# A change to a kernel

A Trainium2 kernel in raw Bass. Each change is traced through the code before it is run; then its result is given, and at the end why.

## The inputs

From the reference program:

~~~python
kernel_name = 'mk_seq_preln_d2_jaxref_r8_5db1d4'
~~~

The reference program's inputs, by name, type and shape:

~~~text
L0_attn_x: float32 [4, 512, 256]
L0_attn_Wq: float32 [256, 256]
L0_attn_bq: float32 [256]
L0_attn_Wkv: float32 [32, 256]
L0_attn_bkv: float32 [32]
L0_ffn_gate_w: float32 [2, 256]
L0_ffn_w_gate: float32 [2, 1024, 256]
L0_ffn_w_up: float32 [2, 1024, 256]
L0_ffn_w_down: float32 [2, 256, 1024]
L1_attn_W_xproj: float32 [48, 256]
L1_attn_W_dt: float32 [256, 32]
L1_attn_b_dt: float32 [256]
L1_attn_A_log: float32 [256, 8]
L1_attn_D_param: float32 [256]
L1_ffn_gate_w: float32 [64, 256]
L1_ffn_w_gate: float32 [64, 256, 176]
L1_ffn_w_up: float32 [64, 256, 176]
L1_ffn_w_down: float32 [64, 176, 256]
L1_ffn_sh_gate: float32 [352, 256]
L1_ffn_sh_up: float32 [352, 256]
L1_ffn_sh_down: float32 [256, 352]
~~~

## The kernel

This version passes the check below. Parts that the changes do not touch are left out, as marked.

~~~python
from contextlib import ExitStack
import concourse.bass as bass
from concourse import mybir
F32 = mybir.dt.float32
U32 = mybir.dt.uint32
I32 = mybir.dt.int32
ALU = mybir.AluOpType
ACT = mybir.ActivationFunctionType
AX = mybir.AxisListType.X
P = 128
B, L, D = 4, 512, 256
N = B * L
J = L // P
K = D // P
H, HD = 16, 16
QKV = D + 2 * HD
FF = 1024
HALF = FF // 512
S0 = J + 1
SLOTS = S0 * P
STEPS = S0 * HALF
NS = 8
# ... lines 23 to 29 stand in the diff
RING = 8
RING_IN_BIG = 5
ROW_RING = 8
FSH = 2 * F1
SH_ROWS = [128, 128, FSH - 256]
XW = D + E
ROWS = N + CAP
# ... lines 37 to 44 left out
ZS = len(LOG1P) + 1
# ... lines 46 to 49 left out
class Ring:
    def __init__(self, slots):
        self.slots, self.k, self.wide = slots, 0, False
    def next(self, uses=1):
        k = self.k
        self.free_at = k - (0 if self.wide else 1)
        self.wide = uses > 1
        self.k += uses
        return k % self.slots, k
    def so_far(self):
        return self.k
def wait_from_one(eng, sem, count):
    if not isinstance(count, int) or count > 0:
        eng.wait_ge(sem, count)
def wait_apart(eng, passed, *waits):
    for sem, value in waits:
        wait_from_one(eng, sem, value)
    if any(not isinstance(v, int) for _, v in waits):
        eng.sem_inc(passed, 1)
def build(nc, x, wq_t, bq, wkv_t, bkv, gate0, wg0_t, wu0_t, wd0_t, wx_t, wdt_t, b_dt, a_log, d_par,
          gate1_t, wg1, wu1, wd1, shg_t, shu_t, shd_t, out):
    with ExitStack() as ctx:
        def sb(name, shape, dt=F32):
            return ctx.enter_context(nc.sbuf_tensor(name, shape, dt))
        def ps(name):
            return ctx.enter_context(nc.psum_tensor(name, [P, 512], F32))
        def sem(name):
            return ctx.enter_context(nc.semaphore(name))
        x_res = sb("x_res", [P, B * J, D])
        ident = sb("ident", [P, P])
# ... lines 80 to 91 left out
        dn0 = big[:, 2 * K * 2 * FF:].rearrange("p (e c d) -> p e c d", e=2, c=8)
# ... lines 93 to 103 left out
            gu1.append(area[:, at_gu:at_dn].rearrange("p (a f) -> p a f", a=4))
            dn1.append(area[0:FC, at_dn:at_dn + 4 * D].rearrange("p (a d) -> p a d", a=4))
        w_x = sb("w_x", [P, K, R + 2 * NS])
# ... lines 107 to 113 stand in the diff
        ln_st = [sb(f"ln_st{i}", [P, J, 6]) for i in range(4)]
        ln_mv = [sb(f"ln_mv{i}", [P, J, 2]) for i in range(4)]
        ln_w = [sb(f"ln_w{i}", [P, 3, J]) for i in range(4)]
# ... lines 117 to 123 left out
        h0_t = act_buf[:, 1024:2048].rearrange("p (s f) -> p s f", s=2)
# ... lines 125 to 132 left out
        xs = in_front["xs"].rearrange("p (s d) -> p s d", s=S0)
        sig = sb("sig", [P, 2, 512])
        xf = sb("xf", [P, J, XW])
        back_t = sb("back_t", [P, K, J, P])
        y_fm = back_t[:].rearrange("p k j t -> p k (j t)")
        x_dbl = sb("x_dbl", [R + 2 * NS, L])
        bc = sb("bc", [P, 2 * NS, L])
        sp_z = sb("sp_z", [P, K, L])
# ... lines 141 to 153 stand in the diff
        top = sb("top", [P, J, 8])
# ... lines 155 to 162 stand in the diff
        at = [0]
        def carve(n):
            at[0] += n
            return area[:, at[0] - n:at[0]]
# ... lines 167 to 171 left out
        h1_t = carve(4 * P)[0:FC, :].rearrange("p (s c t) -> p s c t", s=2, c=2)
        yo = carve(2 * D).rearrange("p (s d) -> p s d", s=2)
        clear = carve(XW)
# ... lines 175 to 183 stand in the diff
        table = nc.dram_tensor("table", (ROWS, XW), F32).ap()
        odd_out = nc.dram_tensor("odd_out", (ROWS, D), F32).ap()
        x_loaded = [sem(f"x_loaded{b}") for b in range(B)]
        w_attn_loaded = sem("w_attn_loaded")
        w_ffn_loaded = sem("w_ffn_loaded")
        w_ssm_loaded = sem("w_ssm_loaded")
# ... lines 190 to 194 left out
        turn_filled = sem("turn_filled")
        turn_moved = sem("turn_moved")
        misc_filled = sem("misc_filled")
# ... lines 198 to 207 stand in the diff
        route_steps = sem("route_steps")
        route_exp = sem("route_exp")
        rows_sorted = sem("rows_sorted")
# ... lines 211 to 215 left out
        bc_stored = sem("bc_stored")
        bc_loaded = sem("bc_loaded")
        z_ready = sem("z_ready")
# ... lines 219 to 231 stand in the diff
        scores_copied = sem("scores_copied")
        top_steps = sem("top_steps")
        round_steps = sem("round_steps")
        table_stored = sem("table_stored")
        out_stored = sem("out_stored")
# ... lines 237 to 251 left out
        passed = {e: sem(f"passed_{e}") for e in ("sp", "pool", "pe", "dve")}
        order = [("F", "ffn_in"), ("B", "ssm_in"), ("R", "rounds", 0), ("A", "attn_in"), ("B", "ssm_proj"),
# ... lines 254 to 259 left out
                 ("F", "ffn", 7), ("A", "route_slots"), ("B", "ssm", 6),
                 ("F", "ffn", 8), ("B", "ssm", 7), ("F", "ffn", 9),
                 ("B", "ssm_skip"), ("R", "rounds", 1), ("B", "ssm_out"), ("F", "ffn_tail"), ("B", "gates_in"),
                 ("R", "rounds", 2), ("B", "gates"), ("B", "places"), ("B", "shared", 0), ("L", "rounds", 0),
                 ("F", "ffn_out"), ("A", "ffn_load"), ("B", "shared", 1), ("L", "rounds", 1), ("L", "rounds", 2),
                 ("L", "tables"), ("B", "shared", 2), ("N", "ssm_norm"), ("B", "shared_out")]
        order = [(*stage, 0)[0:3] for stage in order]
# ... lines 267 to 274 stand in the diff
        def run(eng, stages, skips=()):
            def turn_of(batch, sides):
                for side, name, s in order:
                    if side not in sides:
                        continue
                    for ring, uses, mine in skips:
                        if name not in mine and in_stage(uses, name, s):
                            ring.next(uses[name])
                    if name in stages:
                        stages[name](batch + AHEAD[side], s)
            batches = {"A": range(B), "F": range(B), "B": range(B), "R": range(B - 1), "L": [B - 1],
                       "N": range(B)}
            for turn_no in range(-2, B):
                turn_of(turn_no, [side for side in AHEAD if turn_no + AHEAD[side] in batches[side]])
# ... lines 289 to 299 left out
        def _(sp):
            _, misc, _, _ = rings()
            def row(v, n):
                return v.rearrange("(o n) -> o n", o=1).broadcast_to([P, n])
            xv = x.rearrange("(t p) d -> p t d", p=P)
            sp.dma_start(x_res[:, 0:J, :], xv[:, 0:J, :]).then_inc(x_loaded[0], 16)
            sp.dma_start(w_qkv[:, :, 0:D], wq_t.rearrange("(k p) n -> p k n", p=P)).then_inc(w_attn_loaded, 16)
            sp.dma_start(w_qkv[:, :, D:QKV], wkv_t.rearrange("(k p) n -> p k n", p=P)).then_inc(w_attn_loaded, 16)
            sp.dma_start(b_qkv[:, 0:D], row(bq, D)).then_inc(w_attn_loaded, 16)
            sp.dma_start(b_qkv[:, D:QKV], row(bkv, 2 * HD)).then_inc(w_attn_loaded, 16)
            sp.dma_start(g0_row[:].rearrange("p e d -> p (e d)"),
                         row(gate0.rearrange("e d -> (e d)"), 2 * D)).then_inc(w_attn_loaded, 16)
            for e in range(2):
# ... lines 313 to 315 left out
                sp.dma_start(dn0[:, e, :, :], wd0_t[e].rearrange("(c p) d -> p c d", p=P)).then_inc(w_ffn_loaded, 16)
            for b in range(1, B):
                sp.dma_start(x_res[:, b * J:(b + 1) * J, :], xv[:, b * J:(b + 1) * J, :]).then_inc(x_loaded[b], 16)
            sp.dma_start(a_col[:], a_log.rearrange("(k p) n -> p k n", p=P)).then_inc(w_ssm_loaded, 16)
# ... lines 320 to 326 stand in the diff
            sp.dma_start(w_shd[:, 0:2, :], shd_t[0:256, :].rearrange("(c p) d -> p c d", p=P)).then_inc(w_tail_loaded, 16)
            sp.dma_start(w_shd[0:SH_ROWS[2], 2, :], shd_t[256:FSH, :]).then_inc(w_tail_loaded, 16)
            def ffn_load(b, _):
                wait_apart(sp, passed["sp"], (rows_sorted, (b + 1) * 16 * J))
# ... lines 331 to 337 stand in the diff
                _, use = misc.next(1 + K)
                wait_apart(sp, passed["sp"], (misc_moved, use + 1))
                sp.dma_start(bc_dram, x_dbl[R:R + 2 * NS, :]).then_inc(bc_stored, 16)
                wait_apart(sp, passed["sp"], (bc_stored, (b + 1) * 16))
                wait_apart(sp, passed["sp"], (hc_ready, b * GROUPS))
                sp.dma_start(bc[:].rearrange("p n l -> p (n l)"),
                             bc_dram.rearrange("(o n) l -> o (n l)", o=1).broadcast_to([P, 2 * NS * L])
                             ).then_inc(bc_loaded, 16)
            def places(b, _):
                wait_apart(sp, passed["sp"], (scores_copied, b + 1))
                sp.dma_start(table[0:N, :].rearrange("(b j p) d -> p b j d", b=B, p=P)[:, b, :, :],
                             xf[:]).then_inc(table_stored, 16)
            def shared_out(b, _):
                _, use = misc.next(2)
                wait_apart(sp, passed["sp"], (misc_moved, use + 2))
                sp.dma_start(out[0:N, :].rearrange("(b j p) d -> p b j d", b=B, p=P)[:, b, :, :],
# ... lines 354 to 360 stand in the diff
                    wait_apart(sp, passed["sp"], (down1_filled, p - RING + 1))
                for g, w in ((0, wg1), (1, wu1)):
                    sp.dma_start(gu1[q % RING][:, :, g * F1:(g + 1) * F1],
# ... lines 364 to 371 left out
            run(sp, dict(ffn_load=ffn_load, ffn_out=ffn_out, ssm_proj=ssm_proj, places=places, shared_out=shared_out,
                         weights_ahead=weights_ahead),
                [(misc, MISCS, ("ssm_proj", "shared_out"))])
# ... lines 375 to 377 left out
            sp.wait_ge(out_stored, 16 * B)
            for added in rows_added:
                sp.wait_ge(added, 16 * PAIRS)
# ... lines 381 to 387 stand in the diff
            pool.wait_ge(pool_consts, 3)
            nc.gpsimd.affine_select(out=ident[:], in_=ident[:], compare_op=ALU.not_equal, fill=1.0, base=0,
# ... lines 390 to 392 left out
            for dst, pattern, base, mult in ((tok_local[:], [[P, J]], 0, 1),
# ... lines 394 to 399 left out
            pool.dma_start(sorted_dram.rearrange("(s p) d -> p s d", p=P),
                           clear[:, 0:D].unsqueeze(1).broadcast_to([P, S0, D])).then_inc(scratch_clear, 16)
            pool.dma_start(table[N:ROWS, :], clear[0:CAP, :]).then_inc(scratch_clear, 16)
            pool.dma_start(out[N:ROWS, :], clear[0:CAP, 0:D]).then_inc(scratch_clear, 16)
# ... lines 404 to 409 left out
            def route_slots(b, _):
                wait_apart(pool, passed["pool"], (ln_steps[1], (b + 1) * LN), (route_steps, (b + 1) * RT),
                           (sorted_loaded, b * 16))
                for j in range(J):
                    pool.indirect_dma_start(sorted_dram, bass.IndirectOffsetOnAxis(slot_new[:, j:j + 1], 0),
                                            xn_f[:, j, :], None).then_inc(rows_sorted, 16)
            def ffn_out(b, _):
                wait_apart(pool, passed["pool"], (slot_kept, (b + 1) * 2), (ys_stored, (b + 1) * 16))
# ... lines 418 to 449 stand in the diff
            def fetch(p):
                pool.indirect_dma_start(xg[p % ROW_RING], None, table,
                                        bass.IndirectOffsetOnAxis(idx_get[:, p:p + 1], 0)
                                        ).then_inc(xg_loaded[p % ROW_RING], 16)
            def tables(b, _):
                pool.wait_ge(ids_steps, 6)
# ... lines 456 to 463 stand in the diff
                for e in range(2):
                    wait_from_one(pool, rows_added[e], 16 * p)
                    pool.indirect_dma_start((out, odd_out)[e],
                                            bass.IndirectOffsetOnAxis(idx_add[:, 2 * p + e:2 * p + e + 1], 0),
                                            yo[e * CAP:(e + 1) * CAP, p % 2, :], None, compute_op=ALU.add
# ... lines 469 to 477 left out
        def _(pe):
            turn, misc, gu, _ = rings()
            expert_of, gu_use, h_use = {}, {}, {}
            def transposes(blocks, *ready):
                slot, use = turn.next()
                wait_apart(pe, passed["pe"], (turn_moved, use - 1), *ready)
                for col, rows, width, src in blocks:
                    mm = pe.transpose(turn_ps[slot][0:width, col:col + rows], src, ident[0:rows, 0:rows])
                mm.then_inc(turn_filled, 1)
            def turn_tiles(src, tiles):
# ... lines 488 to 490 left out
                pe.wait_ge(turn_moved, turn.so_far())
            def attn_turn(b, _):
# ... lines 493 to 497 left out
            def attn_qkv(b, _):
                for j in range(J):
                    _, use = misc.next()
                    wait_from_one(pe, misc_moved, use)
                    for k in range(K):
                        mm = pe.matmul(misc_ps[:, 0:QKV], xn_attn_t[:, k, j, :], w_qkv[:, k, :],
                                       start=(k == 0), stop=(k == K - 1))
                    mm.then_inc(misc_filled, 1)
            def route_slots(b, _):
                pe.wait_ge(route_steps, b * RT + RT_SEL)
                _, use = misc.next()
                wait_from_one(pe, misc_moved, use)
                pe.matmul(misc_ps[:, 0:J], before_me[:], rt[:, 6, 0:J], start=True, stop=True)
                pe.matmul(misc_ps[:, J:2 * J], ones[:], rt[:, 6, 0:J], start=True, stop=True).then_inc(misc_filled, 1)
            def ffn_in(b, _):
                if b == 0:
                    pe.wait_ge(w_ffn_loaded, 16 * 6)
                wait_apart(pe, passed["pe"], (route_steps, (b + 1) * RT))
# ... lines 516 to 519 left out
            def gate_up(b, s):
                j, half = s // HALF, s % HALF
                slot, use = gu.next()
                gu_use[s] = use
                wait_from_one(pe, gu_used, gu.free_at)
                for g, bank in ((0, gate_ps[slot]), (1, up_ps[slot])):
                    for k in range(K):
                        mm = pe.matmul(bank[:], xs_t[:, k, j, :],
                                       gu0[:, expert_of[j], k, g, half * 512:(half + 1) * 512],
                                       start=(k == 0), stop=(k == K - 1))
                mm.then_inc(gu_filled, 1)
            def turn_h(b, s):
# ... lines 532 to 558 stand in the diff
                turn_tiles(xf, J)
            def ssm_proj(b, _):
                _, use = misc.next()
                pe.wait_ge(misc_moved, use)
                for k in range(K):
                    mm = pe.matmul(misc_ps[0:R + 2 * NS, :], w_x[:, k, :], y_fm[:, k, :],
                                   start=(k == 0), stop=(k == K - 1))
                mm.then_inc(misc_filled, 1)
                for c in range(K):
                    _, use = misc.next()
# ... lines 569 to 576 stand in the diff
            def gates_in(b, _):
                pe.wait_ge(w_tail_loaded, 16 * 5)
                pe.wait_ge(ln_steps[3], (b + 1) * LN)
                turn_tiles(xf, J)
            def gates(b, _):
                _, use = misc.next()
                pe.wait_ge(misc_moved, use)
                for j in range(J):
                    for k in range(K):
                        mm = pe.matmul(misc_ps[:, j * E:(j + 1) * E], back_t[:, k, j, :], w_g1[:, k, :],
                                       start=(k == 0), stop=(k == K - 1))
                mm.then_inc(misc_filled, 1)
            def places(b, _):
                transposes([(j * P, P, E, marked[:, j, 0:E]) for j in range(J)], (top_steps, (b + 1) * TOP))
            def shared(b, m):
                rows = SH_ROWS[m]
                slot, use = gu.next(2 if m == 2 else 1)
                pe.wait_ge(gu_used, gu.free_at)
                for g, bank in ((0, gate_ps[slot]), (1, up_ps[slot])):
                    for k in range(K):
                        mm = pe.matmul(bank[0:rows, :], w_sh[:, k, g, m * P:m * P + rows], y_fm[:, k, :],
                                       start=(k == 0), stop=(k == K - 1))
                    if g == 1 or m == 2:
                        mm.then_inc(gu_filled, 1)
            def shared_out(b, _):
                pe.wait_ge(gu_used, gu.so_far())
                for j0 in range(0, J, 2):
                    _, use = misc.next()
                    pe.wait_ge(misc_moved, use)
                    for jj in range(2):
                        for m, rows in enumerate(SH_ROWS):
                            mm = pe.matmul(misc_ps[:, jj * D:(jj + 1) * D],
                                           hsh_t[0:rows, m, (j0 + jj) * P:(j0 + jj + 1) * P],
                                           w_shd[0:rows, m, :], start=(m == 0), stop=(m == 2))
                    mm.then_inc(misc_filled, 1)
            def tables(b, _):
                pe.wait_ge(ids_steps, 3)
# ... lines 614 to 621 stand in the diff
                for k in range(K):
                    mm = pe.transpose(turn_ps[0][:, k * P:(k + 1) * P], xg[slot][:, k * P:(k + 1) * P], ident[:])
                mm.then_inc(xg_turned, 1)
            def gate_up1(p, q, i):
# ... lines 626 to 628 left out
                for k in range(K):
                    for e in range(2):
                        mm = pe.matmul(gate_ps[q % 2][e * CAP:(e + 1) * CAP, 0:FSH],
                                       xg_t[:, q % 2, k, e * CAP:(e + 1) * CAP], gu1[q % RING][:, e * K + k, :],
                                       start=(k == 0), stop=(k == K - 1))
                mm.then_inc(gu1_filled, 1)
            def turn_h1(p, par):
                pe.wait_ge(h1_ready, p + 1)
                wait_from_one(pe, h1t_ready, p)
                for c in range(2):
                    mm = pe.transpose(turn_ps[1][0:FC, c * P:(c + 1) * P], h1[:, par, c * FC:(c + 1) * FC], ident[:])
                mm.then_inc(h1_turned, 1)
            def down1(p, slot):
# ... lines 642 to 644 left out
                for c in range(2):
                    for e in range(2):
                        mm = pe.matmul(y_ps[par][e * CAP:(e + 1) * CAP, 0:D],
                                       h1_t[:, par, c, e * CAP:(e + 1) * CAP], dn1[slot % RING][:, e * 2 + c, :],
                                       start=(c == 0), stop=(c == 1))
                mm.then_inc(down1_filled, 1)
# ... lines 651 to 664 left out
        def _(act):
            act.preload_act_table_set("exp_and_others")
            turn, misc, gu, _ = rings()
            def move_turned(out_ap, of_bank):
                slot, use = turn.next()
                act.wait_ge(turn_filled, use + 1)
                nc.scalar.copy(out_ap, of_bank(turn_ps[slot])).then_inc(turn_moved, 1)
# ... lines 672 to 676 left out
            def attn_turn(b, _):
# ... lines 678 to 684 left out
            def ffn_in(b, _):
                move_tiles(xs_t, S0)
            def half_tanh(rows, uses):
                slot, use = gu.next(uses)
                act.wait_ge(gu_filled, use + uses)
                wait_from_one(act, gu_used, gu.free_at)
                nc.scalar.activation(sig[0:rows, slot, :], gate_ps[slot][0:rows, :], ACT.Tanh, scale=0.5
                                     ).then_inc(tanh_ready, 1)
# ... lines 693 to 706 stand in the diff
            def ssm_in(b, _):
                if b == 0:
                    act.wait_ge(w_ssm_loaded, 16 * 5)
                    nc.scalar.activation(a_col[:], a_col[:], ACT.Exp).then_inc(a_ready, 1)
                move_tiles(back_t, J)
            def ssm_proj(b, _):
                _, use = misc.next(1 + K)
                act.wait_ge(misc_filled, use + 1)
                wait_from_one(act, bc_stored, b * 16)
                nc.scalar.copy(x_dbl[:], misc_ps[0:R + 2 * NS, :]).then_inc(misc_moved, 1)
            def ssm_exp(b, _):
                act.wait_ge(z_ready, (b + 1) * K)
                nc.scalar.activation(sp_e, sp_z[:], ACT.Abs).then_inc(sp_funcs, 1)
                act.wait_ge(sp_funcs, b * 2 + 1)
                nc.scalar.activation(sp_e, sp_e, ACT.Exp, scale=-1.0).then_inc(sp_funcs, 1)
            def ssm(b, g):
                c, n0 = g // (NS // GROUP), g % (NS // GROUP) * GROUP
                if n0 == 0:
                    act.wait_ge(z_steps, (b * K + c + 1) * ZS)
# ... lines 726 to 739 stand in the diff
                _, use = misc.next()
                act.wait_ge(misc_moved, use + 1)
                nc.scalar.activation(sc[:], sc[:], ACT.Exp).then_inc(gate_exp, 1)
            def places(b, _):
                wait_from_one(act, round_steps, b * RD)
                act.wait_ge(dve_consts, 4)
                move_turned(work[:, CAP:CAP + L], lambda bank: bank[0:E, :])
            def shared(b, m):
                half_tanh(SH_ROWS[m], 2 if m == 2 else 1)
            def tables(b, _):
# ... lines 750 to 758 stand in the diff
                               ).then_inc(xgt_ready, 1)
            def move_h1(p, par):
                act.wait_ge(h1_turned, p + 1)
                nc.scalar.copy(h1_t[:, par, :, :], turn_ps[1][0:FC, 0:2 * P].rearrange("p (c t) -> p c t", c=2)
# ... lines 763 to 776 left out
        def _(dve):
            turn, misc, gu, silu_ring = rings()
            tt, ts, stt = nc.vector.tensor_tensor, nc.vector.tensor_scalar, nc.vector.scalar_tensor_tensor
# ... lines 780 to 782 left out
            def norm(n, b, dst):
                s, w, mv = ln_steps[n], ln_w[n], ln_mv[n]
                for j in range(J):
                    nc.vector.bn_stats(ln_st[n][:, j, :], x_res[:, b * J + j, :]).then_inc(s, 1)
                wait_apart(dve, passed["dve"], (s, b * LN + J))
# ... lines 788 to 790 left out
                ts(w[:, 0, :], mv[:, :, 1], EPS, None, ALU.add).then_inc(s, 1)
                dve.wait_ge(s, b * LN + 2 * J + 1)
                v, t, r = (w[:, row, :] for row in range(3))
                ts(t.bitcast(I32), v.bitcast(I32), 1, None, ALU.logical_shift_right).then_inc(s, 1)
                dve.wait_ge(s, b * LN + 2 * J + 2)
                ts(r.bitcast(I32), t.bitcast(I32), -1.0, float(HALF_EXPONENT), ALU.mult, ALU.add).then_inc(s, 1)
                for step in range(NEWTON):
                    dve.wait_ge(s, b * LN + 2 * J + 3 + 3 * step)
                    tt(t, r, r, ALU.mult).then_inc(s, 1)
                    dve.wait_ge(s, b * LN + 2 * J + 4 + 3 * step)
                    stt(out=t, in0=t, scalar=-0.5, in1=v, op0=ALU.mult, op1=ALU.mult).then_inc(s, 1)
                    dve.wait_ge(s, b * LN + 2 * J + 5 + 3 * step)
                    stt(out=r, in0=t, scalar=1.5, in1=r, op0=ALU.add, op1=ALU.mult).then_inc(s, 1)
# ... lines 804 to 816 left out
            def attn_qkv(b, _):
# ... lines 818 to 839 left out
            def attn_add(b, _):
# ... lines 841 to 851 left out
                xb = x_res[:, bass.ds(b * J, J), :]
# ... lines 853 to 870 left out
            def route_slots(b, _):
# ... lines 872 to 881 left out
                dve.wait_ge(misc_filled, use + 1)
                nc.vector.tensor_copy(rt[:, 7, :], misc_ps[:, 0:2 * J]).then_inc(misc_moved, 1)
                dve.wait_ge(misc_moved, use + 1)
                nc.vector.tensor_tensor_scan(rt[:, 8, 0:J], ones[:, 0:J], rt[:, 7, J:2 * J], 0.0,
                                             ALU.mult, ALU.add).then_inc(s, 1)
                tt(rt[:, 9, 0:J], rt[:, 7, 0:J], rt[:, 7, J:2 * J], ALU.subtract).then_inc(s, 1)
                tt(rt[:, 10, 0:J], rt[:, 6, 0:J], last_slot[:], ALU.mult).then_inc(s, 1)
                dve.wait_ge(s, b * RT + 18)
                tt(rt[:, 11, 0:J], rt[:, 9, 0:J], rt[:, 8, 0:J], ALU.add).then_inc(s, 1)
                dve.wait_ge(s, b * RT + 19)
                tt(rt[:, 12, 0:J], tok_local[:], rt[:, 11, 0:J], ALU.subtract).then_inc(s, 1)
                dve.wait_ge(s, b * RT + 20)
                tt(slot_new[:], rt[:, 12, 0:J], rt[:, 10, 0:J], ALU.add).then_inc(s, 1)
                ts(rt_ex[:], tile_thr[:], rt[0:1, 8, J - 1:J], None, ALU.is_le).then_inc(s, 1)
            def silu(rows, dst, uses):
                slot, use = gu.next(uses)
# ... lines 898 to 904 left out
                for u in range(0, 512, w):
                    stt(out=dst[:, u:u + w], in0=s[:, u:u + w], scalar=0.5, in1=up_ps[slot][0:rows, u:u + w],
                        op0=ALU.mult, op1=ALU.mult).then_inc(gu_used, 1)
            def ffn_in(b, _):
# ... lines 909 to 912 left out
            def ffn(b, s):
                silu(P, h0[:, s % 2, :], 1)
            def ffn_out(b, _):
                dve.wait_ge(yt_loaded, (b + 1) * 16 * J)
                dve.wait_ge(slot_kept, (b + 1) * 2)
                for j in range(J):
                    xt = x_res[:, b * J + j, :]
                    stt(out=xt, in0=xs[:, j, :], scalar=slot_w[:, j:j + 1], in1=xt,
                        op0=ALU.mult, op1=ALU.add).then_inc(x_after_ffn, 1)
                wait_apart(dve, passed["dve"], (x_after_ffn, (b + 1) * J))
            def ssm_norm(b, _):
                wait_apart(dve, passed["dve"], (table_stored, b * 16))
                norm(2, b, xf)
# ... lines 926 to 931 stand in the diff
                    _, use = misc.next()
                    dve.wait_ge(misc_filled, use + 1)
                    ts(sp_z[:, c, :], misc_ps[:], bdt_col[:, c:c + 1], None, ALU.add).then_inc(misc_moved, 1)
                dve.wait_ge(misc_moved, use + 1)
                dve.sem_inc(z_ready, K)
            def ssm_delta(b, c):
                s, done = z_steps, (b * K + c) * ZS
                e, d = sp_e[:, c, :], delta[:, c, :]
                dve.wait_ge(sp_funcs, b * 2 + 2)
                ts(d, e, LOG1P[-1], None, ALU.mult).then_inc(s, 1)
                for k in range(len(LOG1P) - 2, -1, -1):
                    dve.wait_ge(s, done + len(LOG1P) - 1 - k)
                    stt(out=d, in0=d, scalar=LOG1P[k], in1=e, op0=ALU.add, op1=ALU.mult).then_inc(s, 1)
# ... lines 945 to 983 stand in the diff
                _, use = misc.next()
                s = gate_steps
                dve.wait_ge(misc_filled, use + 1)
                lg = misc_ps[:, 0:J * E].rearrange("p (j e) -> p j e", j=J)
                reduce(sc_s[:, 0, :], lg, AX, ALU.max).then_inc(s, 1)
                dve.wait_ge(s, b * GT + 1)
                tt(sc[:], lg, wide(sc_s[:, 0, :], E), ALU.subtract).then_inc(misc_moved, 1)
                dve.wait_ge(gate_exp, b + 1)
                reduce(sc_s[:, 1, :], sc[:], AX, ALU.add).then_inc(s, 1)
# ... lines 993 to 996 left out
                tt(sc66[:, :, 0:E], sc[:], wide(sc_s[:, 2, :], E), ALU.mult).then_inc(s, 1)
                wait_apart(dve, passed["dve"], (s, (b + 1) * GT))
            def places(b, _):
# ... lines 1000 to 1007 left out
                wait_apart(dve, passed["dve"], (s, b * TOP + J + 2))
# ... lines 1009 to 1012 left out
                stt(out=marked[:, :, 0:E], in0=marked[:, :, 0:E], scalar=-3.0,
                    in1=wide(tok_value[:, bass.ds(b * J, J)], E), op0=ALU.is_equal, op1=ALU.mult).then_inc(s, 1)
            values_turned = {}
            def rounds(b, m):
                s = round_steps
                if m == 0:
                    dve.wait_ge(turn_moved, values_turned[b])
# ... lines 1020 to 1026 left out
                if last == ROUNDS:
                    nc.vector.tensor_copy(work[:, 0:CAP], keep[:]).then_inc(s, 1)
                    dve.wait_ge(s, (b + 1) * RD)
            def shared(b, m):
                silu(SH_ROWS[m], hsh_t[0:SH_ROWS[m], m, :], 2 if m == 2 else 1)
            def shared_out(b, _):
                for j0 in range(0, J, 2):
                    _, use = misc.next()
                    dve.wait_ge(misc_filled, use + 1)
                    tt(o_sb[:, j0:j0 + 2, :], x_res[:, bass.ds(b * J + j0, 2), :],
                       misc_ps[:].rearrange("p (j d) -> p j d", j=2), ALU.add).then_inc(misc_moved, 1)
# ... lines 1038 to 1041 left out
            def tables(b, _):
# ... lines 1043 to 1048 left out
                turn.next()
                dve.wait_ge(turn_moved, turn.so_far())
                by_pair = ids_t.rearrange("p (n e) -> p n e", e=2)
                for e in range(2):
                    rows = slice(e * CAP, (e + 1) * CAP)
                    nc.vector.tensor_copy(idx_get[rows, :], by_pair[rows, :, e]).then_inc(ids_steps, 1)
# ... lines 1055 to 1064 stand in the diff
                for added in rows_added:
                    wait_from_one(dve, added, 16 * (p - 1))
                for e in range(2):
                    rows = slice(e * CAP, (e + 1) * CAP)
                    col = D + e + 2 * p
                    ts(yo[rows, par, :], y_ps[par][rows, 0:D], xg[slot][rows, bass.ds(col, 1)], None,
                       ALU.mult).then_inc(yo_halves, 1)
# ... lines 1072 to 1085 left out
def kernel(**inputs):
# ... lines 1087 to 1089 left out
    def arr(name, *axes):
        a = np.asarray(inputs[name])
        return np.ascontiguousarray(a.transpose(axes) if axes else a)
    arrays = {
        "x": arr("L0_attn_x").reshape(N, D),
        "wq_t": arr("L0_attn_Wq", 1, 0), "bq": arr("L0_attn_bq"),
        "wkv_t": arr("L0_attn_Wkv", 1, 0), "bkv": arr("L0_attn_bkv"),
        "gate0": arr("L0_ffn_gate_w"),
# ... lines 1098 to 1104 stand in the diff
        "shd_t": arr("L1_ffn_sh_down", 1, 0),
    }
    nc = bacc.Bacc("TRN2", target_bir_lowering=False, num_devices=1)
# ... lines 1108 to 1113 left out
~~~

## The check

Each version is built for the chip and then run in the instruction-level simulator with its race detector on. The run must end, and the outputs must be finite and agree with the reference within bounds. A version can fail by a data race, a semaphore race, a deadlock, NaN or inf, wrong values, a read of memory that it has not written, or a refusal by the build. The simulator fills memory that was never written with NaN and refuses most reads of bytes that still belong to an earlier tile. The race detector takes semaphore waits and drains, with what follows from them, as order. Queue order serves between TensorE's matmuls and transposes, except in the row-tile case below; on another engine it does not order a compute instruction's write after an earlier compute instruction's read, whatever the distance. It also counts as data races, when nothing orders them, two engines on one PSUM bank and 32-partition quadrant, reads included; two matmuls from different row tiles of one tiling mode into one bank and quadrant; and two Pool instructions in which different Q7 cores both read or both write the same 16 partitions, the cores being counted from each operand's start partition. A wait on an engine's compute instruction covers its earlier compute instructions. Most reads of SBUF or PSUM bytes last written under another tensor's name are refused, padding included.

## Change 1, to the kernel above

~~~diff
--- before.py
+++ after.py
@@ -23,7 +23,8 @@
 R = D // 8
 GROUP = 2
 GROUPS = K * NS // GROUP
-C_ON_VECTOR = (B - 2, B - 1)
+PER_CHUNK = GROUPS // K
+HS_RING = 3
 E, CAP, TOPK, F1 = 64, 64, 6, 176
 FC = F1 // 2
 PAIRS = E // 2
@@ -107,7 +108,8 @@
         w_dt = sb("w_dt", [R, D])
         bdt_col = sb("bdt_col", [P, K])
         a_col = sb("a_col", [P, K, NS])
-        d_row = sb("d_row", [P, D])
+        d_col = sb("d_col", [P, K])
+        d_diag = sb("d_diag", [P, K, P])
         w_g1 = sb("w_g1", [P, K, E])
         w_sh = sb("w_sh", [P, K, 2, FSH])
         w_shd = sb("w_shd", [P, 3, D])
@@ -141,13 +143,11 @@
         hsh_t = sb("hsh_t", [P, 3, L])
         sp_e = hsh_t[:, 0:K, :]
         io_buf = sb("io_buf", [P, J * D])
-        y_tok = io_buf[:].rearrange("p (j d) -> p j d", j=J)
-        o_sb = y_tok
-        q_buf = y_tok
+        o_sb = io_buf[:].rearrange("p (j d) -> p j d", j=J)
+        q_buf = o_sb
         delta = sb("delta", [P, K, L])
         d_a = sb("d_a", [P, 2, GROUP, L])
-        hs = sb("hs", [P, 2, GROUP, L])
-        y_half = sb("y_half", [P, L])
+        hs = sb("hs", [P, HS_RING, GROUP, L])
         sc = sb("sc", [P, J, E])
         sc66 = sb("sc66", [P, J, E + 2])
         sc_s = sb("sc_s", [P, 3, J])
@@ -155,8 +155,8 @@
         marked = sb("marked", [P, J, E + 2])
         work = sb("work", [CAP, CAP + L])
         keep = sb("keep", [CAP, CAP])
-        ids = sb("ids", [CAP, 2, CAP])
-        ids_z = sb("ids_z", [CAP, CAP])
+        ids = sp_z[0:CAP, 0, 0:2 * CAP].rearrange("e (a s) -> e a s", a=2)
+        ids_z = sp_z[0:CAP, 1, 0:CAP]
         idx_get = sb("idx_get", [P, PAIRS], U32)
         idx_add = sb("idx_add", [CAP, E], U32)
         area = bc[:].rearrange("p n l -> p (n l)")
@@ -175,9 +175,9 @@
         gate_ps = [ps("gate_ps0"), ps("gate_ps1")]
         up_ps = [ps("up_ps0"), ps("up_ps1")]
         turn_ps = [ps("turn_ps0"), ps("turn_ps1")]
-        down_ps = ps("down_ps")
+        ssm_ps = ps("ssm_ps")
         misc_ps = ps("misc_ps")
-        y_ps = [down_ps, misc_ps]
+        y_ps = [ssm_ps, misc_ps]
         sorted_dram = nc.dram_tensor("sorted_dram", (SLOTS, D), F32).ap()
         ysorted_dram = nc.dram_tensor("ysorted_dram", (SLOTS, D), F32).ap()
         bc_dram = nc.dram_tensor("bc_dram", (2 * NS, L), F32).ap()
@@ -198,10 +198,9 @@
         misc_moved = sem("misc_moved")
         gu_filled = sem("gu_filled")
         gu_used = sem("gu_used")
-        down_filled = sem("down_filled")
-        down_moved = sem("down_moved")
         tanh_ready = sem("tanh_ready")
         silu_steps = sem("silu_steps")
+        y_copied = sem("y_copied")
         ln_steps = [sem(f"ln_steps{i}") for i in range(4)]
         attn_steps = sem("attn_steps")
         attn_exp = sem("attn_exp")
@@ -219,13 +218,13 @@
         z_steps = sem("z_steps")
         sp_funcs = sem("sp_funcs")
         du_ready = sem("du_ready")
-        skip_steps = sem("skip_steps")
+        diag_ready = sem("diag_ready")
         da_ready = sem("da_ready")
         dbu_ready = sem("dbu_ready")
         scanned = sem("scanned")
         hc_ready = sem("hc_ready")
-        sum_steps = sem("sum_steps")
         group_summed = sem("group_summed")
+        y_moved = sem("y_moved")
         x_after_ssm = sem("x_after_ssm")
         gate_steps = sem("gate_steps")
         gate_exp = sem("gate_exp")
@@ -267,8 +266,10 @@
         AHEAD = {"A": 2, "F": 1, "B": 0, "R": -1, "L": 0, "N": 1}
         TURNS = dict(attn_turn=2, ffn_in=3, ffn=1, ffn_tail=1, ssm_in=2, ssm_out=2, gates_in=2, places=1,
                      tables=1)
-        MISCS = dict(attn_qkv=J, route_slots=1, ssm_proj=1 + K, gates=1, shared_out=2)
+        MISCS = dict(attn_qkv=J, route_slots=1, ssm_proj=1 + K, gates=1, shared_out=2, ffn=1, ffn_tail=1)
         def in_stage(uses, name, s):
+            if uses is MISCS and name == "ffn":
+                return 1 if s >= 3 and s % HALF == 1 else 0
             return 0 if name == "ffn" and s == 0 else uses.get(name, 0)
         def rings():
             return Ring(2), Ring(1), Ring(2), Ring(1)
@@ -320,7 +321,7 @@
             sp.dma_start(w_x[:], wx_t.rearrange("(k p) n -> p k n", p=P)).then_inc(w_ssm_loaded, 16)
             sp.dma_start(w_dt[:], wdt_t).then_inc(w_ssm_loaded, 16)
             sp.dma_start(bdt_col[:], b_dt).then_inc(w_ssm_loaded, 16)
-            sp.dma_start(d_row[:], row(d_par, D)).then_inc(w_ssm_loaded, 16)
+            sp.dma_start(d_col[:], d_par).then_inc(w_ssm_loaded, 16)
             sp.dma_start(w_g1[:], gate1_t.rearrange("(k p) n -> p k n", p=P)).then_inc(w_tail_loaded, 16)
             for g, w in ((0, shg_t), (1, shu_t)):
                 sp.dma_start(w_sh[:, :, g, :], w.rearrange("(k p) f -> p k f", p=P)).then_inc(w_tail_loaded, 16)
@@ -331,7 +332,7 @@
                 wait_apart(sp, passed["sp"], (x_after_ffn, b * J))
                 sp.dma_start(xs, sorted_dram.rearrange("(s p) d -> p s d", p=P)).then_inc(sorted_loaded, 16)
             def ffn_out(b, _):
-                wait_apart(sp, passed["sp"], (down_moved, (b + 1) * S0))
+                wait_apart(sp, passed["sp"], (y_copied, (b + 1) * S0))
                 wait_apart(sp, passed["sp"], (yt_loaded, b * 16 * J))
                 sp.dma_start(ysorted_dram.rearrange("(s p) d -> p s d", p=P), xs).then_inc(ys_stored, 16)
             def ssm_proj(b, _):
@@ -354,7 +355,7 @@
                              o_sb).then_inc(out_stored, 16)
             def weights(p, q, i):
                 if isinstance(p, int) and p < RING_IN_BIG:
-                    sp.wait_ge(down_filled, B * S0)
+                    sp.wait_ge(y_copied, B * S0)
                 elif isinstance(p, int) and p < RING:
                     sp.wait_ge(x_after_ffn, B * J)
                 else:
@@ -381,7 +382,6 @@
             sp.wait_ge(sums_added, 16)
         @block.gpsimd
         def _(pool):
-            tt = nc.gpsimd.tensor_tensor
             nc.gpsimd.memset(clear, 0.0).then_inc(pool_consts, 1)
             nc.gpsimd.memset(ones[:], 1.0).then_inc(pool_consts, 1)
             nc.gpsimd.memset(ident[:], 0.0).then_inc(pool_consts, 1)
@@ -418,32 +418,6 @@
                 for j in range(J):
                     pool.indirect_dma_start(xs[:, j, :], None, ysorted_dram,
                                             bass.IndirectOffsetOnAxis(slot_idx[:, j:j + 1], 0)).then_inc(yt_loaded, 16)
-            def ssm_delta(b, c):
-                pool.wait_ge(z_steps, (b * K + c + 1) * ZS)
-                tt(sp_z[:, c, :], delta[:, c, :], y_fm[:, c, :], ALU.mult).then_inc(du_ready, 1)
-                if c == 0:
-                    pool.wait_ge(bc_loaded, (b + 1) * 16)
-                    delta_b(b, 0)
-            def ssm_skip(b, _):
-                xn = xf[:, :, 0:D]
-                tt(xn, xn, d_row[:].unsqueeze(1).broadcast_to([P, J, D]), ALU.mult).then_inc(skip_steps, 1)
-                pool.wait_ge(skip_steps, b * 2 + 1)
-                xb = x_res[:, bass.ds(b * J, J), :]
-                tt(xb, xb, xn, ALU.add).then_inc(skip_steps, 1)
-            def delta_b(b, g):
-                c, n0 = g // (NS // GROUP), g % (NS // GROUP) * GROUP
-                wait_from_one(pool, group_summed, b * GROUPS + max(g - 1, 0))
-                pool.wait_ge(du_ready, b * K + c + 1)
-                tt(hs[:, g % 2, :, :], sp_z[:, c, :].unsqueeze(1).broadcast_to([P, GROUP, L]), bc[:, n0:n0 + GROUP, :],
-                   ALU.mult).then_inc(dbu_ready, 1)
-            def ssm(b, g):
-                if g + 1 < GROUPS:
-                    delta_b(b, g + 1)
-                if b not in C_ON_VECTOR:
-                    pool.wait_ge(scanned, b * GROUPS + g + 1)
-                    n0 = NS + g % (NS // GROUP) * GROUP
-                    tt(hs[:, g % 2, :, :], hs[:, g % 2, :, :], bc[:, n0:n0 + GROUP, :], ALU.mult
-                       ).then_inc(hc_ready, 1)
             def gates(b, _):
                 wait_apart(pool, passed["pool"], (gate_steps, (b + 1) * GT))
                 nc.gpsimd.tensor_copy(xf[:, :, D:XW], sc66[:, :, 0:E]).then_inc(scores_copied, 1)
@@ -456,8 +430,7 @@
                 pool.wait_ge(table_stored, 16 * B)
                 for p in range(ROW_RING):
                     fetch(p)
-            run(pool, dict(route_slots=route_slots, ffn_out=ffn_out, ssm_delta=ssm_delta, ssm=ssm, ssm_skip=ssm_skip, gates=gates,
-                           tables=tables))
+            run(pool, dict(route_slots=route_slots, ffn_out=ffn_out, gates=gates, tables=tables))
             pool.wait_ge(out_stored, 16 * B)
             for p in range(PAIRS):
                 pool.wait_ge(yo_halves, 2 * (p + 1))
@@ -532,27 +505,25 @@
                 pe.wait_ge(gu_used, gu_use[s] + 1)
                 h_use[s] = turn.so_far()
                 transposes([(c * P, P, P, h0[:, s % 2, c * P:(c + 1) * P]) for c in range(4)])
-            def down(b, s):
-                j, half = s // HALF, s % HALF
-                pe.wait_ge(turn_moved, h_use[s] + 1)
-                if half == 0:
-                    wait_from_one(pe, down_moved, b * S0 + j)
-                for c in range(4):
-                    mm = pe.matmul(down_ps[:, 0:D], h0_t[:, s % 2, c * P:(c + 1) * P],
-                                   dn0[:, expert_of[j], half * 4 + c, :],
-                                   start=(half == 0 and c == 0), stop=(half == 1 and c == 3))
-                if half == 1:
-                    mm.then_inc(down_filled, 1)
+            def down(b, j):
+                _, use = misc.next()
+                pe.wait_ge(turn_moved, h_use[j * HALF + HALF - 1] + 1)
+                wait_apart(pe, passed["pe"], (misc_moved, use))
+                for half in range(HALF):
+                    for c in range(4):
+                        mm = pe.matmul(misc_ps[:, 0:D], h0_t[:, half, c * P:(c + 1) * P],
+                                       dn0[:, expert_of[j], half * 4 + c, :],
+                                       start=(half == 0 and c == 0), stop=(half == HALF - 1 and c == 3))
+                mm.then_inc(misc_filled, 1)
             def ffn(b, s):
                 gate_up(b, s)
+                if s >= 3 and s % HALF == 1:
+                    down(b, s // HALF - 1)
                 if s >= 1:
                     turn_h(b, s - 1)
-                if s >= 2:
-                    down(b, s - 2)
             def ffn_tail(b, _):
                 turn_h(b, STEPS - 1)
-                down(b, STEPS - 2)
-                down(b, STEPS - 1)
+                down(b, S0 - 1)
             def ssm_in(b, _):
                 pe.wait_ge(w_ssm_loaded, 16 * 5)
                 pe.wait_ge(ln_steps[2], (b + 1) * LN)
@@ -569,8 +540,25 @@
                     pe.wait_ge(misc_moved, use)
                     pe.matmul(misc_ps[:], w_dt[:, c * P:(c + 1) * P], x_dbl[0:R, :], start=True, stop=True
                               ).then_inc(misc_filled, 1)
+            def sum_states(b, g):
+                c = g // PER_CHUNK
+                if b == 0 and g == 0:
+                    pe.wait_ge(diag_ready, K)
+                if g % PER_CHUNK == 0:
+                    wait_from_one(pe, y_moved, b * K + c)
+                    pe.matmul(ssm_ps[:], d_diag[:, c, :], y_fm[:, c, :], start=True, stop=False)
+                pe.wait_ge(hc_ready, b * GROUPS + g + 1)
+                for n in range(GROUP):
+                    mm = pe.matmul(ssm_ps[:], ident[:], hs[:, g % HS_RING, n, :], start=False,
+                                   stop=(g % PER_CHUNK == PER_CHUNK - 1 and n == GROUP - 1))
+                mm.then_inc(group_summed, 1)
+            def ssm(b, g):
+                if g >= 1:
+                    sum_states(b, g - 1)
+            def ssm_skip(b, _):
+                sum_states(b, GROUPS - 1)
             def ssm_out(b, _):
-                pe.wait_ge(group_summed, (b + 1) * GROUPS)
+                pe.wait_ge(y_moved, (b + 1) * K)
                 for j0 in range(0, J, 2):
                     transposes([((jj * K + c) * P, P, P, y_fm[:, c, (j0 + jj) * P:(j0 + jj + 1) * P])
                                 for jj in range(2) for c in range(K)])
@@ -614,8 +602,8 @@
                 transposes([(0, CAP, P, ids[:].rearrange("e a s -> e (a s)"))])
                 pe.wait_ge(turn_moved, turn.so_far())
             run(pe, dict(attn_turn=attn_turn, attn_qkv=attn_qkv, route_slots=route_slots, ffn_in=ffn_in, ffn=ffn,
-                         ffn_tail=ffn_tail, ssm_in=ssm_in, ssm_proj=ssm_proj, ssm_out=ssm_out, gates_in=gates_in,
-                         gates=gates, places=places, shared=shared, shared_out=shared_out, tables=tables))
+                         ffn_tail=ffn_tail, ssm_in=ssm_in, ssm_proj=ssm_proj, ssm=ssm, ssm_skip=ssm_skip,
+                         ssm_out=ssm_out, gates_in=gates_in, gates=gates, places=places, shared=shared, shared_out=shared_out, tables=tables))
             def turn_rows(p, slot, count):
                 pe.wait_ge(xg_loaded[slot], 16 * count)
                 wait_from_one(pe, xgt_ready, p)
@@ -693,14 +681,17 @@
             def move_h(s):
                 move_turned(h0_t[:, s % 2, :], lambda bank: bank[:])
             def move_y(b, j):
-                act.wait_ge(down_filled, b * S0 + j + 1)
-                nc.scalar.copy(xs[:, j, :], down_ps[:, 0:D]).then_inc(down_moved, 1)
+                _, use = misc.next()
+                act.wait_ge(misc_filled, use + 1)
+                nc.scalar.copy(xs[:, j, :], misc_ps[:, 0:D]).then_inc(misc_moved, 1)
+                act.wait_ge(misc_moved, use + 1)
+                act.sem_inc(y_copied, 1)
             def ffn(b, s):
                 half_tanh(P, 1)
+                if s >= 3 and s % HALF == 1:
+                    move_y(b, s // HALF - 1)
                 if s >= 1:
                     move_h(s - 1)
-                if s >= 3 and (s - 2) % HALF == 1:
-                    move_y(b, (s - 2) // HALF)
             def ffn_tail(b, _):
                 move_h(STEPS - 1)
                 move_y(b, S0 - 1)
@@ -726,14 +717,17 @@
                 if g == 0:
                     act.wait_ge(a_ready, 2)
                     act.wait_ge(dve_consts, 1)
+                if g == PER_CHUNK + 1:
+                    move_sum(b, 0)
                 wait_from_one(act, scanned, b * GROUPS + max(g - 1, 0))
                 for n in range(GROUP):
                     nc.scalar.activation(d_a[:, g % 2, n, 1:L], delta[:, c, 1:L], ACT.Exp,
                                          scale=a_col[:, c, n0 + n:n0 + n + 1]).then_inc(da_ready, 1)
-            def ssm_out(b, _):
-                wait_from_one(act, out_stored, b * 16)
-                for j0 in range(0, J, 2):
-                    move_turned(y_tok[:, j0:j0 + 2, :], lambda bank: bank[:].rearrange("p (j d) -> p j d", j=2))
+            def move_sum(b, c):
+                act.wait_ge(group_summed, b * GROUPS + (c + 1) * PER_CHUNK)
+                nc.scalar.copy(y_fm[:, c, :], ssm_ps[:]).then_inc(y_moved, 1)
+            def ssm_skip(b, _):
+                move_sum(b, K - 1)
             def gates_in(b, _):
                 move_tiles(back_t, J)
             def gates(b, _):
@@ -750,9 +744,9 @@
                 move_turned(ids_t, lambda bank: bank[:, 0:E])
             run(act, dict(attn_turn=attn_turn, attn_score=attn_score, route_gate=route_gate, ffn_in=ffn_in, ffn=ffn,
                           ffn_tail=ffn_tail, ssm_in=ssm_in, ssm_proj=ssm_proj, ssm_exp=ssm_exp, ssm=ssm,
-                          ssm_out=ssm_out, gates_in=gates_in, gates=gates, places=places, shared=shared,
+                          ssm_skip=ssm_skip, gates_in=gates_in, gates=gates, places=places, shared=shared,
                           tables=tables),
-                [(misc, MISCS, ("ssm_proj", "gates"))])
+                [(misc, MISCS, ("ssm_proj", "gates", "ffn", "ffn_tail")), (turn, TURNS, ("ssm_out",))])
             def move_rows(p, par):
                 act.wait_ge(xg_turned, p + 1)
                 nc.scalar.copy(xg_t[:, par, :, :], turn_ps[0][:, 0:K * P].rearrange("p (k t) -> p k t", k=K)
@@ -926,6 +920,8 @@
             def ssm_proj(b, _):
                 if b == 0:
                     dve.wait_ge(a_ready, 1)
+                    for c in range(K):
+                        ts(d_diag[:, c, :], ident[:], d_col[:, c:c + 1], None, ALU.mult).then_inc(diag_ready, 1)
                     ts(a_col[:], a_col[:], -1.0, None, ALU.mult).then_inc(a_ready, 1)
                 misc.next()
                 for c in range(K):
@@ -945,39 +941,31 @@
                 dve.wait_ge(s, done + len(LOG1P))
                 stt(out=d, in0=sp_z[:, c, :], scalar=0.0, in1=d, op0=ALU.max, op1=ALU.add).then_inc(s, 1)
             def ssm(b, g):
+                c, n0 = g // PER_CHUNK, g % PER_CHUNK * GROUP
                 flat = "p n l -> p (n l)"
-                buf = hs[:, g % 2, :, :]
-                dve.wait_ge(da_ready, b * GROUPS * GROUP + GROUP * g + GROUP)
-                dve.wait_ge(dbu_ready, b * GROUPS + g + 1)
+                buf, at = hs[:, g % HS_RING, :, :], b * GROUPS + g
+                if g == 0:
+                    dve.wait_ge(bc_loaded, (b + 1) * 16)
+                if n0 == 0:
+                    tt(sp_z[:, c, :], delta[:, c, :], y_fm[:, c, :], ALU.mult).then_inc(du_ready, 1)
+                    dve.wait_ge(du_ready, b * K + c + 1)
+                wait_from_one(dve, group_summed, at - HS_RING + 1)
+                tt(buf, sp_z[:, c, :].unsqueeze(1).broadcast_to([P, GROUP, L]), bc[:, n0:n0 + GROUP, :], ALU.mult
+                   ).then_inc(dbu_ready, 1)
+                dve.wait_ge(da_ready, at * GROUP + GROUP)
+                dve.wait_ge(dbu_ready, at + 1)
                 nc.vector.tensor_tensor_scan(buf.rearrange(flat), d_a[:, g % 2, :, :].rearrange(flat),
                                              buf.rearrange(flat), 0.0, ALU.mult, ALU.add).then_inc(scanned, 1)
-                if b in C_ON_VECTOR:
-                    n0 = NS + g % (NS // GROUP) * GROUP
-                    dve.wait_ge(scanned, b * GROUPS + g + 1)
-                    tt(buf, buf, bc[:, n0:n0 + GROUP, :], ALU.mult).then_inc(hc_ready, 1)
-                    add_up(b, g)
-                elif g >= 1:
-                    add_up(b, g - 1)
-            def add_up(b, g):
-                c, quarter = g // (NS // GROUP), g % (NS // GROUP)
-                dve.wait_ge(hc_ready, b * GROUPS + g + 1)
-                if quarter == 0:
-                    tt(y_fm[:, c, :], hs[:, g % 2, 0, :], hs[:, g % 2, 1, :], ALU.add).then_inc(group_summed, 1)
-                else:
-                    dve.wait_ge(group_summed, b * GROUPS + g)
-                    tt(y_half[:], hs[:, g % 2, 0, :], hs[:, g % 2, 1, :], ALU.add).then_inc(sum_steps, 1)
-                    dve.wait_ge(sum_steps, b * (GROUPS - K) + g - c)
-                    tt(y_fm[:, c, :], y_fm[:, c, :], y_half[:], ALU.add).then_inc(group_summed, 1)
-            def ssm_skip(b, _):
-                if b not in C_ON_VECTOR:
-                    add_up(b, GROUPS - 1)
+                dve.wait_ge(scanned, at + 1)
+                tt(buf, buf, bc[:, NS + n0:NS + n0 + GROUP, :], ALU.mult).then_inc(hc_ready, 1)
             def ssm_out(b, _):
-                _, use = turn.next(2)
-                dve.wait_ge(turn_moved, use + 2)
-                dve.wait_ge(skip_steps, (b + 1) * 2)
-                xb = x_res[:, bass.ds(b * J, J), :]
-                tt(xb, xb, y_tok, ALU.add).then_inc(x_after_ssm, 1)
-                wait_apart(dve, passed["dve"], (x_after_ssm, b + 1))
+                for j0 in range(0, J, 2):
+                    slot, use = turn.next()
+                    dve.wait_ge(turn_filled, use + 1)
+                    xb = x_res[:, bass.ds(b * J + j0, 2), :]
+                    tt(xb, xb, turn_ps[slot][:].rearrange("p (j d) -> p j d", j=2), ALU.add).then_inc(turn_moved, 1)
+                dve.wait_ge(turn_moved, use + 1)
+                dve.sem_inc(x_after_ssm, 1)
             def gates_in(b, _):
                 norm(3, b, xf)
             def gates(b, _):
@@ -1055,10 +1043,11 @@
                 nc.vector.tensor_copy(idx_add[:], ids_t[0:CAP, :]).then_inc(ids_steps, 1)
             run(dve, dict(attn_in=attn_in, attn_qkv=attn_qkv, attn_score=attn_score, attn_add=attn_add,
                           route_gate=route_gate, route_slots=route_slots, ffn_in=ffn_in, ffn=ffn, ffn_out=ffn_out,
-                          ssm_norm=ssm_norm, ssm_proj=ssm_proj, ssm_delta=ssm_delta, ssm=ssm, ssm_skip=ssm_skip,
+                          ssm_norm=ssm_norm, ssm_proj=ssm_proj, ssm_delta=ssm_delta, ssm=ssm,
                           ssm_out=ssm_out, gates_in=gates_in, gates=gates, places=places, shared=shared,
                           shared_out=shared_out, rounds=rounds, tables=tables),
-                [(turn, TURNS, ("ssm_out", "tables"))])
+                [(turn, TURNS, ("ssm_out", "tables")),
+                 (misc, MISCS, ("attn_qkv", "route_slots", "ssm_proj", "gates", "shared_out"))])
             def weigh(p, slot):
                 par = slot % 2
                 dve.wait_ge(down1_filled, p + 1)
@@ -1098,7 +1087,7 @@
         "wg0_t": arr("L0_ffn_w_gate", 0, 2, 1), "wu0_t": arr("L0_ffn_w_up", 0, 2, 1),
         "wd0_t": arr("L0_ffn_w_down", 0, 2, 1),
         "wx_t": arr("L1_attn_W_xproj", 1, 0), "wdt_t": arr("L1_attn_W_dt", 1, 0),
-        "b_dt": np.ascontiguousarray(arr("L1_attn_b_dt").reshape(K, P).T), "a_log": arr("L1_attn_A_log"), "d_par": arr("L1_attn_D_param"),
+        "b_dt": np.ascontiguousarray(arr("L1_attn_b_dt").reshape(K, P).T), "a_log": arr("L1_attn_A_log"), "d_par": np.ascontiguousarray(arr("L1_attn_D_param").reshape(K, P).T),
         "gate1_t": arr("L1_ffn_gate_w", 1, 0),
         "wg1": arr("L1_ffn_w_gate"), "wu1": arr("L1_ffn_w_up"), "wd1": arr("L1_ffn_w_down"),
         "shg_t": arr("L1_ffn_sh_gate", 1, 0), "shu_t": arr("L1_ffn_sh_up", 1, 0),
~~~

### Trace

1. The hunks, in order.
 - Constants: `PER_CHUNK = GROUPS // K` = 4, `HS_RING = 3`.
 - SBUF: `d_row` gives way to `d_col` and `d_diag`; `y_tok` and `y_half` go; `hs` has 3 slots; `ids`, `ids_z` become views of `sp_z`.
 - PSUM: `down_ps` becomes `ssm_ps`, also `y_ps[0]`.
 - Semaphores: `down_filled`, `down_moved`, `skip_steps`, `sum_steps` go; `y_copied`, `diag_ready`, `y_moved` come.
 - `MISCS` gains `ffn` and `ffn_tail`; `in_stage` gets a special case.
 - SP: loads `d_col`; waits on `y_copied`.
 - Pool: the scan products and the skip leave.
 - PE: `down` moves to `misc_ps`; `sum_states` is new.
 - ACT: `move_y` uses misc, `move_sum` is new, `ssm_out` is removed, and its skip list changes.
 - DVE: builds `d_diag`, computes all scan products, and `ssm_out` reads PSUM itself; its skip list gains misc.
 - Host: `d_par` becomes [P, K].

2. Space and operands. Per partition: `hs` +4096, `d_diag` +1024, `d_col` +8, `d_row` -1024, `y_half` -2048, `ids` -512, `ids_z` -256, a net +1288 bytes. The full total cannot be formed. PSUM keeps 8 tensors of one bank each. The Trainium skill (PSUM) allows one matmul output of 512 fp32, so `ssm_ps[:]` fits. `d_diag` is multiplied by a [P, 1] fp32 scalar, legal on VectorE.

3. The down projection. With J = 4, S0 = 5, STEPS = 10. `if s >= 3 and s % HALF == 1` gives s = 3, 5, 7, 9 for j = 0, 1, 2, 3; the tail gives j = 4. At s = 3, j = 0, PE waits `turn_moved` for `h_use[1]`, set by `turn_h(b, 1)` at s = 2. Could ACT overwrite `h0_t[:, 0]` under it? ACT does `move_y(b, 0)`, with `misc_filled` >= use + 1, before `move_h(2)`, so the overwrite follows the down matmuls. At s = 9 the same holds with h6, h7. In the tail, j = 4 waits for `h_use[9]`, set just before. Closed.

4. The misc counts. `in_stage` gives 1 for exactly s = 3, 5, 7, 9, and `ffn_tail` gives 1: five per batch, as PE takes. ACT names `ffn`, `ffn_tail`, `ssm_proj`, `gates` as `mine` and calls `misc.next` in them. DVE skips the two ffn names because they are not in its `mine`; SP skips them too. The counts agree. This fixes the meaning of the third tuple member: stages in which the engine advances the ring itself. All others are advanced by `run`, by `if name not in mine and in_stage(uses, name, s): ring.next(uses[name])`.

5. The state sum. GROUPS = 8. g = 0: PE starts `ssm_ps` with `d_diag[:, 0]`, then adds `hs` slot 0 after `hc_ready` 1. Slot reuse at g = 3: DVE waits `group_summed` >= at - 2 = 1, which covers g = 0. g = 4: PE waits `y_moved` >= b*2 + 1. ACT issues `move_sum(b, 0)` at stage g = 5, waiting for `group_summed` b*8 + 4; PE performs `sum_states(b, 3)` at stage 4, and its g = 4 sum at stage 5. Does that form a cycle? DVE at g = 5 needs `group_summed` at - 2, meaning g = 3 summed, which PE gave already. No cycle. g = 7 is summed in `ssm_skip` and moved by `move_sum(b, 1)`. Overwriting `y_fm[:, c]` follows the PE reads through `group_summed`, and the DVE read of it through `hc_ready`. Closed.

6. The turn ring on ACT. Before, ACT had no turn skip: it evacuated every turned bank. Now ACT has no `ssm_out` stage, so two turns per batch must be passed over. The list reads `(turn, TURNS, ("ssm_out",))`. By step 4 this names `ssm_out` as ACT's own and makes `run` advance `turn` for every other name of `TURNS`. Could the meaning be reversed for this ring? DVE passes `(turn, TURNS, ("ssm_out", "tables"))` and calls `turn.next()` in just those two stages, so the meaning is the same.

7. The first trips by hand. `move_turned` has `slot, use = turn.next()` and `act.wait_ge(turn_filled, use + 1)`, on the same ring object. The first turned stage is `attn_turn`, with TURNS value 2. `run` first moves k from 0 to 2. The body of ACT's `attn_turn` is left out; if its first move is a `move_turned`, it takes use = 2 and waits `turn_filled` >= 3. PE, which has no skips, fills uses 0 and 1, so `turn_filled` = 2. For use 2 it waits `turn_moved` >= use - 1 = 1, and `turn_tiles` ends by waiting `turn_moved` for `turn.so_far()`. ACT has moved nothing, so both stand still.

8. Does this rest on the left-out body? A visible stage gives the same: in `ffn` s = 1, `run` adds 1 and `move_h(0)` adds another, while PE adds one in `turn_h`. In `ssm_in` there is 2 from `run` on top of what `move_tiles` takes. ACT's target therefore runs ahead of PE's fills by the skipped amount at every such stage, and PE can be at most two fills ahead of `turn_moved`. Only `ssm_out` lags by 2 per batch, far less than the surplus, and comes later. Nothing else increments `turn_filled`. The hang holds on every schedule.

9. The remaining places. DVE `ssm_out` increments `turn_moved` itself after `turn_filled`, in ring order with ACT's moves if counts were right. `x_after_ssm` follows its wait. `ids` on `sp_z` is written in `tables`, after the last scan. `y_copied` is incremented after a wait on `misc_moved`. None offers an earlier failure.

10. Weighing. The down, misc and scan protocols close. The ACT turn skip is inverted and stops ACT and PE at the first turned tiles, before any output. The forecast is a deadlock; the small unknown is the space total.

Verdict before the run: it deadlocks (chance of passing: 3 in 100).

### Result

The version deadlocked.

~~~text
DeadlockException: Deadlock detected!
simulate(): machine quiescent with 57 timeline(s) still parked — deadlock:
  core 0 I-303: parked on SemWait { wait: SyncWait { sync_type: semaphore, id: 122, ant_name: Some("ln_steps1"), wait_mode: sem_ge_imm, wait_value: Some(24), wait_reg: None }, receive_overhead_ns: 8 }
  core 0 I-4800: parked on SemWait { wait: SyncWait { sync_type: semaphore, id: 112, ant_name: Some("turn_filled"), wait_mode: sem_ge_imm, wait_value: Some(3), wait_reg: None }, receive_overhead_ns: 8 }
  core 0 I-5624: parked on SemWait { wait: SyncWait { sync_type: semaphore, id: 114, ant_name: Some("misc_filled"), wait_mode: sem_ge_imm, wait_value: Some(1), wait_reg: None }, receive_overhead_ns: 7 }
[cut]
~~~

## Trying a fix

Steps 6 to 8 found this: ACT's list `(turn, TURNS, ("ssm_out",))` is inverted, and the printed `turn_filled` wait for 3 is the target of step 7. A repair of that list must name every turned stage that ACT moves. Step 9 passed three missing orders, mended too: `z_steps` before `sp_z`, the turned banks, `out_stored`.

~~~diff
--- before.py
+++ after.py
@@ -563,4 +563,5 @@
                     transposes([((jj * K + c) * P, P, P, y_fm[:, c, (j0 + jj) * P:(j0 + jj + 1) * P])
                                 for jj in range(2) for c in range(K)])
+                pe.wait_ge(turn_moved, turn.so_far())
             def gates_in(b, _):
                 pe.wait_ge(w_tail_loaded, 16 * 5)
@@ -747,5 +748,6 @@
                           ssm_skip=ssm_skip, gates_in=gates_in, gates=gates, places=places, shared=shared,
                           tables=tables),
-                [(misc, MISCS, ("ssm_proj", "gates", "ffn", "ffn_tail")), (turn, TURNS, ("ssm_out",))])
+                [(misc, MISCS, ("ssm_proj", "gates", "ffn", "ffn_tail")),
+                 (turn, TURNS, ("attn_turn", "ffn_in", "ffn", "ffn_tail", "ssm_in", "gates_in", "places", "tables"))])
             def move_rows(p, par):
                 act.wait_ge(xg_turned, p + 1)
@@ -948,4 +950,5 @@
                     dve.wait_ge(bc_loaded, (b + 1) * 16)
                 if n0 == 0:
+                    dve.wait_ge(z_steps, (b * K + c + 1) * ZS)
                     tt(sp_z[:, c, :], delta[:, c, :], y_fm[:, c, :], ALU.mult).then_inc(du_ready, 1)
                     dve.wait_ge(du_ready, b * K + c + 1)
@@ -1022,4 +1025,5 @@
                     _, use = misc.next()
                     dve.wait_ge(misc_filled, use + 1)
+                    wait_from_one(dve, out_stored, b * 16)
                     tt(o_sb[:, j0:j0 + 2, :], x_res[:, bass.ds(b * J + j0, 2), :],
                        misc_ps[:].rearrange("p (j d) -> p j d", j=2), ALU.add).then_inc(misc_moved, 1)
~~~

ACT now skips only `ssm_out`, so its targets match PE's fills. The `z_steps` wait orders `delta` and `sp_z` before the product. The PE wait keeps ACT's `ffn_tail` move from filling DVE's count, and `out_stored` guards `o_sb`, which the removed ACT stage guarded. Each wait needs only work placed earlier, so a new cycle is unlikely. A race over left-out lines or the unproven space total remains the main risk. Chance of passing: 80 in 100.

The patched version passed the check.

The run confirms the skip list; the patched version was not run on a chip. It cures the fault and orders more than needed: PE's wait holds `ffn_tail` until DVE's adds end. The `out_stored` wait guesses at left-out lines and may be redundant; none of the three added waits was tested alone. "Step 9 passed three missing orders" is false of `z_steps`, which belongs to steps 5 and 10, and no step speaks of `out_stored`. The printed lines do not show that the `z_steps` order was missing. DVE's closing `turn_moved` wait was another place to mend.

## Why change 1 failed

The rule is in `run`: a `skips` entry advances the ring for the stages that its third member does not name. The engine must therefore name exactly the stages in which it advances that ring itself. Before the change ACT moved the turned banks of every stage in `TURNS`, so it needed no `turn` entry, and one engine alone raised `turn_moved`.

A chip would hang too: the wait cannot be satisfied, and the Trainium skill's page on debugging hangs names unsatisfiable semaphore waits as a cause.

The trace in hindsight. The forecast of a deadlock was right, and steps 6 and 7 decided it. Step 7 leaned on the unprinted `attn_turn` body; the message bears it out.

Step 5 is false in "meaning g = 3 summed": at g = 5 the value `at - 2` asks for three groups, up to g = 2.

Step 9 is false in "in ring order with ACT's moves". DVE's wait for `use + 1` on its second turn could be met by ACT's increment for the next turn. That increment was ordered neither after the wait nor after DVE's second add, so it is a likely semaphore race. The patched version orders it; no run showed it.

Step 10 is doubtful in "scan protocols close", and so is the "Closed" that ends step 5. The removed Pool code waited on `z_steps` before reading `delta`, and DVE's new product had no such wait. DVE writes `delta` itself, and any DVE wait between on a later DVE compute instruction would cover the write. That is a possible data race only, since the stages between are partly left out. The patched version adds the wait; no run showed a race.

To carry over. When an engine gains or loses stages that share a counted ring, read whether the list names stages to pass over or stages it handles, and compute its first wait target against the producer's count. When work moves to another engine, also check each wait of the removed block, and carry it over unless another order already gives it.
